# Deeper gather prefetch for the expert blocks: four row buffers, three blocks ahead, in both MoE layers

A Trainium2 kernel in raw Bass, reviewed for correctness before it was run.

## The reference

~~~python
import numpy as np
import jax
import jax.numpy as jnp
def _softmax(x, axis=-1):
    return jax.nn.softmax(x, axis=axis)
def _gelu(x):
    return jax.nn.gelu(x, approximate=True)
def _silu(x):
    return jax.nn.silu(x)
def _sigmoid(x):
    return jax.nn.sigmoid(x)
def _layernorm(x, axis=-1, eps=1e-05):
    m = jnp.mean(x, axis=axis, keepdims=True)
    v = jnp.var(x, axis=axis, keepdims=True)
    return (x - m) / jnp.sqrt(v + eps)
def _scatter_add(tgt, idx, src, axis=0):
    return tgt.at[idx].add(src)
def _segment_sum(src, seg, n):
    return jax.ops.segment_sum(src, seg, n)
kernel_name = 'mk_metaformer_d2_conv_nhwc1024_r4_0cff22'
def setup_inputs(seed: int=0):
    np.random.seed(seed)
    _w = jnp.asarray
    def _rec_inputs():
        import jax
        import jax.numpy as jnp
        _gk = jax.random.key(seed)
        x = -0.0002221 + 1 * jax.random.normal(jax.random.fold_in(_gk, 1), (4, 24, 16, 256), jnp.float32)
        return x
    x = _rec_inputs()
    def _L0_conv_setup():
        import jax, jax.numpy as jnp
        import numpy as np
        DIM = 256
        NUM_HEADS = 16
        HEAD_DIM = DIM // NUM_HEADS
        key = jax.random.key(seed)
        k_x, k_qkv, k_proj, k_b = jax.random.split(key, 4)
        B, N, P, C = (4, 24, 16, DIM)
        x = jax.random.normal(k_x, (B, N, P, C), dtype=jnp.float32)
        s = 1.0 / np.sqrt(C)
        W_qkv = jax.random.uniform(k_qkv, (C, 3 * C), minval=-s, maxval=s, dtype=jnp.float32)
        W_proj = jax.random.uniform(k_proj, (C, C), minval=-s, maxval=s, dtype=jnp.float32)
        b_proj = jax.random.uniform(k_b, (C,), minval=-s, maxval=s, dtype=jnp.float32)
        return {'x': x, 'W_qkv': W_qkv, 'W_proj': W_proj, 'b_proj': b_proj}
    _L0_conv_all = _L0_conv_setup()
    _L0_conv_in = {k: v for k, v in _L0_conv_all.items() if k in ('W_qkv', 'W_proj', 'b_proj')}
    del _L0_conv_all
    def _L0_ffn_setup():
        import jax, jax.numpy as jnp
        import numpy as np
        B, S, D, F, E, K = (4, 512, 256, 1024, 8, 2)
        key = jax.random.key(seed)
        ks = jax.random.split(key, 6)
        sc = 0.02
        return {'x': jax.random.normal(ks[0], (B, S, D), jnp.float32), 'gate_w': jax.random.normal(ks[1], (D, E), jnp.float32) * sc, 'gate_b': jnp.zeros((E,), jnp.float32), 'w1': jax.random.normal(ks[2], (E, D, F), jnp.float32) * sc, 'b1': jnp.zeros((E, F), jnp.float32), 'w2': jax.random.normal(ks[3], (E, F, D), jnp.float32) * sc, 'b2': jnp.zeros((E, D), jnp.float32)}
    _L0_ffn_all = _L0_ffn_setup()
    _L0_ffn_in = {k: v for k, v in _L0_ffn_all.items() if k in ('gate_w', 'gate_b', 'w1', 'b1', 'w2', 'b2')}
    del _L0_ffn_all
    def _L1_conv_setup():
        import jax, jax.numpy as jnp
        import numpy as np
        DIM = 256
        NUM_HEADS = 16
        HEAD_DIM = DIM // NUM_HEADS
        key = jax.random.key(seed)
        k_x, k_qkv, k_proj, k_b = jax.random.split(key, 4)
        B, N, P, C = (4, 24, 16, DIM)
        x = jax.random.normal(k_x, (B, N, P, C), dtype=jnp.float32)
        s = 1.0 / np.sqrt(C)
        W_qkv = jax.random.uniform(k_qkv, (C, 3 * C), minval=-s, maxval=s, dtype=jnp.float32)
        W_proj = jax.random.uniform(k_proj, (C, C), minval=-s, maxval=s, dtype=jnp.float32)
        b_proj = jax.random.uniform(k_b, (C,), minval=-s, maxval=s, dtype=jnp.float32)
        return {'x': x, 'W_qkv': W_qkv, 'W_proj': W_proj, 'b_proj': b_proj}
    _L1_conv_all = _L1_conv_setup()
    _L1_conv_in = {k: v for k, v in _L1_conv_all.items() if k in ('W_qkv', 'W_proj', 'b_proj')}
    del _L1_conv_all
    def _L1_ffn_setup():
        import jax, jax.numpy as jnp
        import numpy as np
        S, B, H = (512, 4, 256)
        I = 672
        E = 8
        TOP_K = 2
        key = jax.random.key(seed)
        ks = jax.random.split(key, 6)
        scale = 0.02
        return {'hidden_states': jax.random.normal(ks[0], (S, B, H), jnp.float32), 'router_w': jax.random.normal(ks[1], (H, E), jnp.float32) * scale, 'W1': jax.random.normal(ks[2], (E, H, 2 * I), jnp.float32) * scale, 'b1': jax.random.normal(ks[3], (E, 2 * I), jnp.float32) * scale, 'W2': jax.random.normal(ks[4], (E, I, H), jnp.float32) * scale, 'b2': jax.random.normal(ks[5], (E, H), jnp.float32) * scale}
    _L1_ffn_all = _L1_ffn_setup()
    _L1_ffn_in = {k: v for k, v in _L1_ffn_all.items() if k in ('router_w', 'W1', 'b1', 'W2', 'b2')}
    del _L1_ffn_all
    return {'x': x, 'L0_conv_W_qkv': _L0_conv_in['W_qkv'], 'L0_conv_W_proj': _L0_conv_in['W_proj'], 'L0_conv_b_proj': _L0_conv_in['b_proj'], 'L0_ffn_gate_w': _L0_ffn_in['gate_w'], 'L0_ffn_gate_b': _L0_ffn_in['gate_b'], 'L0_ffn_w1': _L0_ffn_in['w1'], 'L0_ffn_b1': _L0_ffn_in['b1'], 'L0_ffn_w2': _L0_ffn_in['w2'], 'L0_ffn_b2': _L0_ffn_in['b2'], 'L1_conv_W_qkv': _L1_conv_in['W_qkv'], 'L1_conv_W_proj': _L1_conv_in['W_proj'], 'L1_conv_b_proj': _L1_conv_in['b_proj'], 'L1_ffn_router_w': _L1_ffn_in['router_w'], 'L1_ffn_W1': _L1_ffn_in['W1'], 'L1_ffn_b1': _L1_ffn_in['b1'], 'L1_ffn_W2': _L1_ffn_in['W2'], 'L1_ffn_b2': _L1_ffn_in['b2']}
def reference(x, L0_conv_W_qkv, L0_conv_W_proj, L0_conv_b_proj, L0_ffn_gate_w, L0_ffn_gate_b, L0_ffn_w1, L0_ffn_b1, L0_ffn_w2, L0_ffn_b2, L1_conv_W_qkv, L1_conv_W_proj, L1_conv_b_proj, L1_ffn_router_w, L1_ffn_W1, L1_ffn_b1, L1_ffn_W2, L1_ffn_b2):
    import jax
    import jax.numpy as jnp
    def _L0_conv_ref(x, W_qkv, W_proj, b_proj):
        import jax, jax.numpy as jnp
        import numpy as np
        DIM = 256
        NUM_HEADS = 16
        HEAD_DIM = DIM // NUM_HEADS
        B, N, P, C = x.shape
        H, hd = (NUM_HEADS, C // NUM_HEADS)
        qkv = (x @ W_qkv).reshape(B, N, P, 3, H, hd)
        q = qkv[..., 0, :, :].mean(axis=2).transpose(0, 2, 1, 3)
        k = qkv[..., 1, :, :].mean(axis=2).transpose(0, 2, 1, 3)
        v = qkv[..., 2, :, :].transpose(0, 3, 1, 4, 2).reshape(B, H, N, hd * P)
        scores = jnp.einsum('bhnd,bhmd->bhnm', q, k) * hd ** (-0.5)
        attn = jax.nn.softmax(scores, axis=-1)
        out = jnp.einsum('bhnm,bhme->bhne', attn, v)
        out = out.reshape(B, H, N, hd, P).transpose(0, 2, 4, 1, 3).reshape(B, N, P, C)
        return out @ W_proj + b_proj
    def _L0_ffn_ref(x, gate_w, gate_b, w1, b1, w2, b2):
        import jax, jax.numpy as jnp
        import numpy as np
        B, S, D, F, E, K = (4, 512, 256, 1024, 8, 2)
        b, s, d = x.shape
        e = gate_w.shape[1]
        xf = x.reshape(-1, d)
        t = xf.shape[0]
        router = jax.nn.softmax(xf @ gate_w + gate_b, axis=-1)
        k_scores, k_idx = jax.lax.top_k(router, K)
        comb = jnp.zeros((t, e), x.dtype).at[jnp.arange(t)[:, None], k_idx].add(k_scores)
        out = jnp.zeros_like(xf)
        for i in range(e):
            h = jax.nn.silu(xf @ w1[i] + b1[i])
            y = h @ w2[i] + b2[i]
            out = out + y * comb[:, i:i + 1]
        return out.reshape(b, s, d)
    def _L1_conv_ref(x, W_qkv, W_proj, b_proj):
        import jax, jax.numpy as jnp
        import numpy as np
        DIM = 256
        NUM_HEADS = 16
        HEAD_DIM = DIM // NUM_HEADS
        B, N, P, C = x.shape
        H, hd = (NUM_HEADS, C // NUM_HEADS)
        qkv = (x @ W_qkv).reshape(B, N, P, 3, H, hd)
        q = qkv[..., 0, :, :].mean(axis=2).transpose(0, 2, 1, 3)
        k = qkv[..., 1, :, :].mean(axis=2).transpose(0, 2, 1, 3)
        v = qkv[..., 2, :, :].transpose(0, 3, 1, 4, 2).reshape(B, H, N, hd * P)
        scores = jnp.einsum('bhnd,bhmd->bhnm', q, k) * hd ** (-0.5)
        attn = jax.nn.softmax(scores, axis=-1)
        out = jnp.einsum('bhnm,bhme->bhne', attn, v)
        out = out.reshape(B, H, N, hd, P).transpose(0, 2, 4, 1, 3).reshape(B, N, P, C)
        return out @ W_proj + b_proj
    def _L1_ffn_ref(hidden_states, router_w, W1, b1, W2, b2):
        import jax, jax.numpy as jnp
        import numpy as np
        S, B, H = (512, 4, 256)
        I = 672
        E = 8
        TOP_K = 2
        s, b, n = hidden_states.shape
        x = hidden_states.reshape(-1, n)
        T = x.shape[0]
        route = (x.astype(jnp.float32) @ router_w).astype(x.dtype)
        w, sel = jax.lax.top_k(route, TOP_K)
        w = jax.nn.softmax(w.astype(jnp.float32), axis=-1).astype(x.dtype)
        cw = jnp.zeros((T, E), x.dtype).at[jnp.arange(T)[:, None], sel].add(w)
        out = jnp.zeros_like(x)
        for e in range(E):
            h = x @ W1[e] + b1[e]
            a, g = jnp.split(h, 2, axis=-1)
            act = a * jax.nn.silu(g)
            out = out + cw[:, e:e + 1] * (act @ W2[e] + b2[e])
        return out.reshape(s, b, n)
    def _gn(v, G=32, eps=1e-05):
        B_, H_, W_, C_ = v.shape
        g = v.reshape(B_, H_, W_, G, C_ // G)
        m = jnp.mean(g, axis=(1, 2, 4), keepdims=True)
        s = jnp.var(g, axis=(1, 2, 4), keepdims=True)
        return ((g - m) / jnp.sqrt(s + eps)).reshape(v.shape)
    def _ln_c(v, eps=1e-06):
        m = jnp.mean(v, axis=-1, keepdims=True)
        s = jnp.var(v, axis=-1, keepdims=True)
        return (v - m) / jnp.sqrt(s + eps)
    def _ln_t(v, eps=1e-05):
        m = jnp.mean(v, axis=-1, keepdims=True)
        s = jnp.var(v, axis=-1, keepdims=True)
        return (v - m) / jnp.sqrt(s + eps)
    def _to_tokens(v):
        B_, H_, W_, C_ = v.shape
        return v.reshape(B_, H_ * W_, C_)
    def _from_tokens(t, like):
        return t.reshape(like.shape)
    x = x + _L0_conv_ref(_ln_c(x), L0_conv_W_qkv, L0_conv_W_proj, L0_conv_b_proj)
    t = _to_tokens(x)
    t = t + _L0_ffn_ref(_ln_t(t), L0_ffn_gate_w, L0_ffn_gate_b, L0_ffn_w1, L0_ffn_b1, L0_ffn_w2, L0_ffn_b2)
    x = _from_tokens(t, x)
    x = x + _L1_conv_ref(_ln_c(x), L1_conv_W_qkv, L1_conv_W_proj, L1_conv_b_proj)
    t = _to_tokens(x)
    t = t + _L1_ffn_ref(_ln_t(t), L1_ffn_router_w, L1_ffn_W1, L1_ffn_b1, L1_ffn_W2, L1_ffn_b2)
    x = _from_tokens(t, x)
    return x
_drawn_inputs = setup_inputs
def setup_inputs(seed=0):
    import zlib
    import numpy as np
    out = dict(_drawn_inputs(seed))
    spreads = {'L0_ffn_gate_b': (0.0, 0.355), 'L0_ffn_b1': (0.0, 0.8), 'L0_ffn_b2': (0.0, 0.308)}
    factors = {'L1_ffn_router_w': 2.743,
     'L1_ffn_W1': 2.911,
     'L1_ffn_b1': 8.0,
     'L1_ffn_W2': 2.91,
     'L1_ffn_b2': 3.914}
    for name, (base, spread) in spreads.items():
        noise = np.random.default_rng([zlib.crc32(name.encode()), seed]).standard_normal(out[name].shape)
        drawn = base * np.exp(spread * noise) if base else spread * noise
        out[name] = jnp.asarray(drawn.astype(out[name].dtype))
    for name, factor in factors.items():
        out[name] = (out[name] * factor).astype(out[name].dtype)
    return out
~~~

## The kernel before

This version passed the check below.

Parts that the change does not touch are left out, as marked.

~~~python
from contextlib import ExitStack
import concourse.bass as bass
from concourse import mybir
F32 = mybir.dt.float32
F32R = mybir.dt.float32r
BF16 = mybir.dt.bfloat16
F16 = mybir.dt.float16
I32 = mybir.dt.int32
ALU = mybir.AluOpType
ACT = mybir.ActivationFunctionType
AX = mybir.AxisListType
P = 128
B, N, PIX, C = 4, 24, 16, 256
BN = B * N
TOKENS = B * N * PIX
TILES = TOKENS // P
KC = C // P
HEADS, HD = 16, 16
HPH = P // HD
GROUP = 4
HGROUPS = HEADS // GROUP
NPT = P // PIX
E, TOPK = 8, 2
PAIRS = TILES * TOPK
ACT_TILES = 8
MAX_BLOCKS = (TOKENS * TOPK + E * (P - 1)) // P
MIN_BLOCKS = TOKENS * TOPK // P
TABLE = MAX_BLOCKS + 3
TAB = MAX_BLOCKS + MAX_BLOCKS % 2
ROW_CHUNKS = 4
BUSY_LOAD, BUSY_TOP, BUSY_LIST, BUSY_GATHER, BUSY_LAST, BUSY_CHUNK = 18, 28, 16, 12, 4, 5
XT_BANKS = (2, 3, 7, 0, 1, 4)
EARLY_PAIRS = (1, 2)
FOLD_PAIR = 1
HELD_SPLIT = 10
SLOTS = 3
SEED_ROWS = 4
V_BANKS = (6, 7, 4)
FOLD_MM, FOLD = 3, 7
PIECES = 4
NEG = -1.0e30
BIG_ROW = 4096
GROUPS = PAIRS // 2
TO_BLOCK = 1.5 * 2.0 ** 30
class Ffn:
    def __init__(self, wide, full, tail, first_tiles, chunk):
        self.wide, self.full, self.tail, self.chunk, self.chunks = wide, full, tail, chunk, wide // chunk
        self.kt = full + int(tail > 0)
        self.hidden = full * P + tail
        self.tiles = (slice(0, first_tiles), slice(first_tiles, self.kt))
        self.seed_wide = wide + (0 if tail else C)
FFN = [Ffn(wide=1024, full=8, tail=0, first_tiles=4, chunk=512), Ffn(wide=1344, full=5, tail=32, first_tiles=2, chunk=336)]
STACK_LOW, STACK_BIAS_LOW, STACK_ROWS = 64, 96, 98
WORDS = [KC * f.wide + f.kt * C for f in FFN]
SLOT_WORDS = max(WORDS)
SEED_WIDE = max(f.seed_wide for f in FFN)
LN_EPS = (1e-6, 1e-5)
class LayerSems:
    def __init__(self, sem, L):
# ... lines 60 to 100 left out
        self.gathered = sem(f"gathered_{L}")
        self.gcol = sem(f"gcol_{L}")
        self.scol = sem(f"scol_{L}")
        self.xT_mm = sem(f"xT_mm_{L}")
        self.xT_hi = sem(f"xT_hi_{L}")
        self.xT_lo = sem(f"xT_lo_{L}")
# ... lines 107 to 113 left out
        if FFN[L].tail:
            self.bias_hot = sem(f"bias_hot_{L}")
        else:
            self.gated = sem(f"gated_{L}")
        self.e_sb = sem(f"e_sb_{L}")
# ... lines 119 to 125 left out
def metaformer(nc, x, conv_w, ffn_w, out):
    with ExitStack() as ctx:
        def sb(name, shape, dt=F32):
            return ctx.enter_context(nc.sbuf_tensor(name, shape, dt))
        def sem(name):
            return ctx.enter_context(nc.semaphore(name))
        banks = ctx.enter_context(nc.psum_tensor("banks", [P, 8, 512], F32))
# ... lines 133 to 136 left out
        with nc.sbuf_tensor("seed_rows", [P, SEED_ROWS * SEED_WIDE], F32) as seed_rows:
# ... lines 138 to 142 left out
        with nc.sbuf_tensor("region_a", [P, 4096], F32) as region_a:
            pass
        with nc.sbuf_tensor("onehot_blk", [P, GROUPS, 4, TAB, 2], BF16) as onehot_blk:
# ... lines 146 to 153 left out
        with nc.sbuf_tensor("region_b", [P, KC * TOKENS], F32) as region_b:
            pass
        expert_io = sb("expert_io", [P, KC * TOKENS - PAIRS * P // 2])
        onehot_row = sb("onehot_row", [P, GROUPS, P, 2], BF16)
        wqkv = sb("wqkv", [P, KC, 3 * C + E])
# ... lines 159 to 188 left out
        b_logit = sb("b_logit", [P, E])
        wprojT = sb("wprojT", [P, KC, C])
        v_logits = sb("v_logits", [BN, PIX, E])
        lg2 = sb("lg2", [P, TILES, E])
        prob8 = sb("prob8", [P, TILES, E])
        past_io = expert_io[:, 2 * C + FFN[1].chunk * 2:]
        cand = past_io[:, 0:TILES * E].rearrange("p (i e) -> p i e", i=TILES)
        m_top = sb("m_top", [P, TOPK, TILES])
# ... lines 197 to 201 left out
        incl = sb("incl", [P, E, TILES])
        place = sb("place", [P, E, TILES])
        slot_of = sb("slot_of", [P, TILES, E])
        term = past_io[:, TILES * E:3 * TILES * E].rearrange("p (k i e) -> p k i e", k=TOPK, e=E)
        padded = sb("padded", [P, E])
        slots_of = sb("slots_of", [P, 1 + E])
        first_slot = sb("first_slot", [P, 1 + E])
        endblk = sb("endblk", [P, E])
        slot_f = sb("slot_f", [P, PAIRS])
        blk_slot = sb("blk_slot", [P, PAIRS])
        less_blk = sb("less_blk", [P, PAIRS], BF16)
        less_row = sb("less_row", [P, PAIRS], BF16)
        blk_cmp = sb("blk_cmp", [1, TABLE, E])
        blk_e = sb("blk_e", [1, 4, TABLE])
        tab_e = sb("tab_e", [1, TABLE], I32)
        tab_pieces = sb("tab_pieces", [1, TABLE], I32)
        tab_blocks = sb("tab_blocks", [1, 1], I32)
        id_sb = sb("id_sb", [P, 2, TAB])
        gather_tab = sb("gather_tab", [P, TABLE], I32)
        scatter_tab = sb("scatter_tab", [P, TABLE], I32)
        gate_tab = sb("gate_tab", [P, TABLE])
        xg = expert_io[:, 0:2 * C]
        y_rows = region_b[:, KC * TOKENS - PAIRS * P // 2:KC * TOKENS - PAIRS * P // 2 + 2 * C]
        silu_g = expert_io[:, 2 * C:2 * C + FFN[1].chunk * 2]
        last_hots = [raw[:, 1, n * TILES * P:(n + 1) * TILES * P].rearrange("p (i t) -> p i t", i=TILES) for n in range(2)]
        last_y = [raw[:, 1, (2 * TILES + 2 * n) * P:][:, 0:C] for n in range(2)]
        last_rel = sb("last_rel", [P, 2, TILES])
        gcol = sb("gcol", [P, 1], I32)
        scol = sb("scol", [P, 4], I32)
        ident = sb("ident", [P, P])
        q_mask = sb("q_mask", [P, HPH])
        in_batch = sb("in_batch", [B, BN], BF16)
        other_batch = sb("other_batch", [B, GROUP, BN], BF16)
        after_or_at = sb("after_or_at", [P, P], BF16)
        ones = sb("ones", [P, P], BF16)
        iota_i = sb("iota_i", [P, P], I32)
        iota = sb("iota", [P, P])
        token_i = sb("token_i", [P, TILES], I32)
        token_id = sb("token_id", [P, TOPK, TILES], F16)
        tile_first = sb("tile_first", [P, TILES])
        less_iota = sb("less_iota", [P, P, 2], BF16)
        scan_keep = sb("scan_keep", [P, E, TILES])
        tie_keep = sb("tie_keep", [P, TILES, E])
        busy_in = sb("busy_in", [P, P], BF16)
        token_blk = onehot_blk[:, :, 0, :, :].bitcast(F16)
        xn_dram = nc.dram_tensor("xn_dram", [TOKENS, C], F32).ap()
        x_logits_dram = nc.dram_tensor("x_logits_dram", [BN * PIX, E], F32).ap()
        mid_dram = nc.dram_tensor("mid_dram", [TOKENS, C], F32).ap()
# ... lines 250 to 278 left out
        def register(b):
            return not isinstance(b, int)
        def after(b, n):
            return register(b) or b >= n
        def y_half(half):
            return y_rows[:, half * C:(half + 1) * C]
        def y_sb(b):
            return y_rows[:, bass.ds((b % 2) * C, C)] if register(b) else y_rows[:, (b % 2) * C:(b % 2 + 1) * C]
        def col(tab, b):
            return tab[:, bass.ds(b, 1)] if register(b) else tab[:, b:b + 1]
        def of_pair(a, j):
            return a[:, j // 2, :, j % 2]
        def pairs_bc(a, n):
            return a.rearrange("p (g r) -> p g r", r=2).unsqueeze(2).to_broadcast([P, a.shape[1] // 2, n, 2])
        def block_count(eng):
            return eng.value_load(tab_blocks[0:1, 0:1], min_val=0, max_val=MAX_BLOCKS - MIN_BLOCKS) + MIN_BLOCKS
        def steps(eng, begin, end_less, blocks, step):
            with eng.Fori(begin, MIN_BLOCKS - end_less) as b:
                step(b)
            with eng.Fori(MIN_BLOCKS - end_less, MAX_BLOCKS - end_less) as b:
                with eng.If(b + end_less < blocks):
                    step(b)
                with eng.Else():
                    eng.nop()
        def block_loop(eng, step, lead, tab=None, gates=None):
            blocks = block_count(eng)
            step(0)
            if gates is not None:
                gates()
            step(1)
            if tab is not None:
                eng.wait_ge(tab, 3)
            steps(eng, 2, lead, blocks, step)
            for n in range(lead, 0, -1):
                step(blocks - n, ahead=False, left=n)
            step(blocks, ahead=False, last=True)
        def piece_range(eng, b):
            if not after(b, 2):
                return None
            return pieces_before(eng, b - 1), pieces_before(eng, b)
        def pieces_before(eng, b):
            return eng.value_load(col(tab_pieces, b - 1), min_val=0, max_val=PIECES * (E - SLOTS))
        def for_pieces(eng, pieces, split):
            if pieces is None:
                return
            first, end = pieces
            def piece(i):
                with eng.If(first + i < end):
                    split(first + i)
                    if i + 1 < PIECES:
                        piece(i + 1)
                with eng.Else():
                    eng.nop()
            piece(0)
        def expert_views(w, L, slot):
            f = FFN[L]
            w1 = w[:, slot, 0:KC * f.wide].rearrange("p (k n) -> p k n", k=KC)
            w2 = w[:, slot, KC * f.wide:KC * f.wide + f.kt * C].rearrange("p (k n) -> p k n", k=f.kt)
            return w1, w2
        def seed_row(L, slot):
            wide = FFN[L].seed_wide
            return seed_rows[:, 0:SEED_ROWS * wide].rearrange("p (s n) -> p s n", s=SEED_ROWS)[:, slot, :]
        def piece_parts(L, q, low):
            tail_words = C if FFN[L].tail else 0
            w = (WORDS[L] - tail_words) // PIECES
            parts = [(slice(0, P), bass.ds((q % PIECES) * w, w))]
            if tail_words:
                n = C // PIECES
                rows = slice(STACK_LOW, STACK_BIAS_LOW + 1) if low else slice(0, STACK_ROWS)
                parts.append((rows, bass.ds((q % PIECES) * n + PIECES * w, n)))
            return parts
        @block.sync
        def _(sp):
# ... lines 352 to 361 left out
            def load_route(L):
                router, router_b = ffn_w[L][0:2]
                sp.dma_start(wroute[:, :, :], router.rearrange("(k p) n -> p k n", p=P)).then_inc(lay[L].route_in, 16)
                sp.dma_start(b_col[:, :], conv_w[L][2].rearrange("(k p) -> p k", p=P), allow_slow_non_contiguous=True).then_inc(lay[L].route_in, 16)
                if router_b is not None:
                    sp.dma_start(broute[:, :], router_b.partition_broadcast(P)).then_inc(lay[L].route_in, 16)
            def load_seed(L, e):
# ... lines 369 to 374 left out
            def seed_loaded():
                sp.wait_ge(seed_dma, 16 * seeds[0])
                sp.sem_inc(seed_in, 1)
            def load_expert(L, e, half):
                f = FFN[L]
                w1, w2 = expert_views(raw, L, half)
                src1 = ffn_w[L][2][e].rearrange("(k p) n -> p k n", p=P)
                src2 = ffn_w[L][4][e][0:f.full * P, :].rearrange("(k p) n -> p k n", p=P)
# ... lines 383 to 391 left out
                for part, (to, src, end) in enumerate(parts):
# ... lines 393 to 397 left out
                    elif 1 <= e <= SLOTS:
                        sp.wait_ge(lay[L].pool_split, PIECES * (e - 1) + pieces)
                    done = part_in[part] if e < SLOTS else raw_dma[half]
                    sp.dma_start(to, src).then_inc(done, 16)
                    if part == PIECES - 1:
                        for to, src in stacked:
                            sp.dma_start(to, src).then_inc(done, 16)
                    if e >= SLOTS:
                        loads[half] += 1 + len(stacked) * (part == PIECES - 1)
                    if e >= SLOTS + 2 and pieces == -(-f.wide // (WORDS[L] // PIECES)):
                        seed_loaded()
            def expert_loaded(L, half):
                sp.wait_ge(raw_dma[half], 16 * loads[half])
                sp.sem_inc(lay[L].raw_ready, 1)
            loads = [0, 0]
# ... lines 413 to 416 left out
            for L in range(2):
# ... lines 418 to 422 left out
                dst = (mid_dram, out_rows)[L].rearrange("(i p) c -> p i c", p=P)
                xn_v = xn_dram.rearrange("(i p) c -> p i c", p=P)
                for g in range(3):
                    sp.wait_ge(s.xn2, 4 * (g + 1))
# ... lines 427 to 451 left out
                if L == 0:
                    sp.wait_ge(s.w_lo, PIECES * E)
                    load_expert(1, 0, 0)
                    sp.wait_ge(s.tab, 2)
                    blocks = block_count(sp)
                    sp.wait_ge(s.gated, blocks)
                    sp.wait_ge(s.added, 16 * (blocks - 2))
                    sp.sem_inc(s.moe_done, 1)
                    load_x(1, mid_dram)
# ... lines 461 to 464 left out
        def _(pool):
# ... lines 466 to 500 left out
            for r in range(2):
                made(pool.tensor_scalar(less_iota[:, :, r], iota[:, :], -1.0, None, ALU.mult))
            if SLOT_WORDS > WORDS[0]:
                made(pool.memset(raw[:, :, WORDS[0]:SLOT_WORDS], 0.0))
            made(pool.memset(gather_tab[:, TAB:TABLE], 0))
            made(pool.memset(one_rows[:, :], 1.0))
            made(pool.memset(scan_keep[:, :, :], 1.0))
# ... lines 508 to 512 left out
            for L in range(2):
                s = lay[L]
                w = WORDS[L] // PIECES
                for q in range(PIECES * SLOTS):
                    e, at = q // PIECES, slice((q % PIECES) * w, (q % PIECES + 1) * w)
                    pool.wait_ge(s.first_hi, q + 1)
                    if q == HELD_SPLIT:
                        pool.wait_ge(x_part, L + 1)
                    if L == 1 and q == 0:
                        pool.wait_ge(last_hot, 4)
                        pool.wait_ge(lay[0].moe_done, 1)
                    if FFN[L].tail and q % PIECES == PIECES - 1:
                        at = slice(at.start, WORDS[L] - C)
                        stack = (slice(STACK_LOW, STACK_BIAS_LOW + 1), slice(WORDS[L] - C, WORDS[L]))
                        pool.wait_ge(s.pool_split, q)
                        made(pool.tensor_tensor(w_hi[stack[0], e, stack[1]], raw[stack[0], 0, stack[1]],
                                                w_hi[stack[0], e, stack[1]].bitcast(F32), ALU.subtract))
                    pool.tensor_tensor(w_lo[:, e, at], raw[:, 0, at], w_hi[:, e, at].bitcast(F32), ALU.subtract
                                       ).then_inc(s.pool_split, 1)
                pool.wait_ge(s.pool_split, PIECES * SLOTS)
                acc = (mid_dram, out_rows)[L]
                pool.wait_ge(s.rows_out, 3 * 16)
                pool.wait_ge(s.tab, 1)
                def gather(b, half):
                    if after(b, 2):
                        pool.wait_ge(s.xT_mm, b - 1)
                        pool.wait_ge(s.gathered, 16 * (b - 1))
                        pool.tensor_copy(gcol[:, :], col(gather_tab, b)).then_inc(s.gcol, 1)
                        pool.wait_ge(s.gcol, b - 1)
                        pool.sem_inc(rows_go, 1)
                    rows = gcol[:, :] if after(b, 2) else gather_tab[:, b:b + 1]
                    pool.indirect_dma_start(out=xg[:, half * C:(half + 1) * C], out_offset=None, in_=xn_dram,
                                            in_offset=bass.IndirectOffsetOnAxis(ap=rows, axis=0)
                                            ).then_inc(s.gathered if after(b, 1) else s.gathered_first, 16)
                def scatter(b, rows, n):
                    pool.tensor_copy(scol[:, n:n + 1], col(scatter_tab, b)).then_inc(s.scol, 1)
                    pool.wait_ge(s.scol, b + 1)
                    pool.wait_ge(s.e_sb, b + 1)
                    if after(b, 1):
                        pool.wait_ge(s.added, 16 * b)
                    pool.sem_inc(rows_go, 1)
                    pool.indirect_dma_start(out=acc, out_offset=bass.IndirectOffsetOnAxis(ap=scol[:, n:n + 1], axis=0),
                                            in_=rows, in_offset=None, bounds_check=TOKENS - 1,
                                            oob_is_err=False, compute_op=ALU.add).then_inc(s.added, 16)
                gather(0, 0)
                gather(1, 1)
                pool.wait_ge(s.store, 3 * 16)
                def step(b, half=0):
                    gather(b + 2, half)
                    if after(b, 1):
                        scatter(b - 1, y_half(1 - half), 1 - half)
                pool.wait_ge(s.tab, 2)
                blocks = block_count(pool)
                step(0)
                pool.wait_ge(s.tab, 3)
                step(1, 1)
                with pool.Fori(2, MIN_BLOCKS - 2, 2) as b:
                    step(b)
                    step(b + 1, 1)
                for n in range(MIN_BLOCKS - 2, MAX_BLOCKS - 1):
                    with pool.If(blocks > n + 1):
                        with pool.If(blocks > n + 2):
                            gather(n + 2, n % 2)
                        with pool.Else():
                            pool.nop()
                        scatter(n - 1, y_half((n - 1) % 2), (n - 1) % 2)
                    with pool.Else():
                        pool.nop()
                if L == 1:
                    for n in range(2):
                        scatter(blocks - 2 + n, last_y[n], 2 + n)
        @block.scalar
        def _(act):
            def high_pieces(L, p, end):
                s, f = lay[L], FFN[L]
                w = WORDS[L] // PIECES
                for q in range(p, end):
                    at = slice((q % PIECES) * w, (q % PIECES + 1) * w)
                    there = (5 if f.tail and q % PIECES == PIECES - 1 else 1) * (q // PIECES + 1)
                    act.wait_ge(part_in[q % PIECES], 16 * (SLOTS * L + there))
                    nc.scalar.copy(w_hi[:, q // PIECES, at], raw[:, 0, at]).then_inc(s.first_hi, 1)
            for L in range(2):
                s, f = lay[L], FFN[L]
                def first_high(p, end):
# ... lines 597 to 707 left out
                def xT_high(b):
                    act.wait_ge(s.xT_mm, b + 1)
                    if after(b, 1):
                        act.wait_ge(s.h_mm, f.chunks * b)
                    nc.scalar.copy(xT_hi[:, :, :], bank[7][:, 0:C].rearrange("p (k s) -> p k s", k=KC)
# ... lines 713 to 715 left out
                def seed(b, e, pair):
                    chunks = slice(2 * pair, 2 * pair + 2)
                    act.wait_ge(seed_in, e + (E * L + 1))
                    if after(b, 1):
                        act.wait_ge((s.h, s.silu)[pair] if L else s.h, 2 * b)
                    nc.scalar.copy(banks[:, chunks, 0:f.chunk], seed_row(L, e % SEED_ROWS)[:, 0:f.wide]
                                   .rearrange("p (c n) -> p c n", c=f.chunks)[:, chunks, :]).then_inc(s.seeded, 1)
                def split(q, b):
                    act.wait_ge(s.e_mm, b - 1)
                    act.wait_ge(s.raw_ready, q // PIECES + 1)
                    for rows, at in piece_parts(L, q, 0):
                        copy = nc.scalar.copy(w_hi[rows, (q // PIECES) % SLOTS, at], raw[rows, (q // PIECES) % 2, at])
                    copy.then_inc(s.w_hi, 1)
                def step(b, ahead=True, last=False, left=0):
                    if after(b, 1):
                        for j in range(2):
                            act.wait_ge(s.hT_mm, 2 * b - 1 + j)
                            if f.tail and not register(b) and b == 1 and j == 1:
                                act.wait_ge(s.bias_hot, 1)
                            if after(b, 2):
                                act.wait_ge(s.e_mm, b - 1)
                            part = f.tiles[j]
# ... lines 738 to 742 left out
                    for j in range(2):
# ... lines 744 to 747 left out
                        if L == 0:
                            if after(b, 1):
                                act.wait_ge(s.hT_mm, 2 * b)
                            nc.scalar.activation(h_sb[:, f.chunk * j:f.chunk * (j + 1)], bank[j][:, 0:f.chunk],
                                                 ACT.Silu).then_inc(s.h, 1)
                        else:
                            if after(b, 1):
                                act.wait_ge(s.h, 2 * b)
                            nc.scalar.activation(silu_g[:, f.chunk * j:f.chunk * (j + 1)], bank[2 + j][:, 0:f.chunk],
# ... lines 757 to 774 left out
                if L == 0:
# ... lines 776 to 781 left out
                    act.wait_ge(fold_mm, FOLD_MM + 2)
                    nc.scalar.copy(wprojT[:, :, :], bank[5][:, :].rearrange("p (k c) -> p k c", k=KC)).then_inc(fold, 1)
        @block.vector
        def _(dve):
# ... lines 786 to 790 left out
            for L in range(2):
# ... lines 792 to 817 left out
                def centre():
                    dve.wait_ge(fold_mm, FOLD_MM * L + 1)
                    dve.wait_ge(s.route_in, 48 if L == 0 else 32)
                    centred = wqkv[:, :, 3 * C:3 * C + E]
                    nc.vector.scalar_tensor_tensor(out=centred, in0=bank[5][:, 0:E].unsqueeze(1).to_broadcast([P, KC, E]),
# ... lines 823 to 940 left out
                def add_projected(j):
# ... lines 942 to 944 left out
                    nc.vector.tensor_tensor(xres_all[:, tiles, :], xres_all[:, tiles, :], banks[:, pair, 0:C + E], ALU.add
                                            ).then_inc(s.attn, 1)
                def top_two(cur, between=None):
                    for k in range(TOPK):
                        chain(nc.vector.tensor_reduce(m_top[:, k, :], cur, AX.X, ALU.max))
# ... lines 950 to 1067 left out
                def gate_bias(b):
# ... lines 1069 to 1072 left out
                    nc.vector.tensor_scalar(gated_bias[:, :], seed_row(L, e % SEED_ROWS)[:, f.wide:f.wide + C],
                                            col(gate_tab, b), None, ALU.mult).then_inc(s.gated, 1)
                    dve.wait_ge(s.gated, b + 1)
                xT_low(0)
# ... lines 1077 to 1106 left out
                def tables(b, ahead, last):
# ... lines 1108 to 1110 left out
                    return pieces
                def step(b, ahead=True, last=False, left=0):
                    if after(b, 1):
                        for j in range(2):
# ... lines 1115 to 1147 left out
                    if after(b, 1):
# ... lines 1149 to 1151 left out
                        else:
                            rows = y_sb(b - 1)
                            if after(b, 3):
                                dve.wait_ge(s.added, 16 * (b - 2))
                        if f.tail:
                            nc.vector.tensor_scalar(rows, bank[6][:, 0:C], col(gate_tab, b - 1), None,
                                                    ALU.mult).then_inc(s.e_sb, 1)
                        else:
                            nc.vector.scalar_tensor_tensor(out=rows, in0=bank[6][:, 0:C],
                                                           scalar=col(gate_tab, b - 1), in1=gated_bias[:, :],
                                                           op0=ALU.mult, op1=ALU.add).then_inc(s.e_sb, 1)
                    if L == 0 and left == 1:
                        gate_bias(b)
                    if ahead and after(b, 2):
                        for_pieces(dve, pieces, split)
                block_loop(dve, step, 1, gates=gates)
        @block.tensor
        def _(pe):
# ... lines 1170 to 1188 left out
            def fold_router(of):
                pe.wait_ge(fold, FOLD * of + 4)
                for k in range(KC):
                    for kd in range(KC):
                        pe.matmul(bank[5][:, k * E:(k + 1) * E], wprojT[:, kd, k * P:(k + 1) * P],
                                  wqkv[:, kd, 3 * C:3 * C + E], start=(kd == 0), stop=(kd == KC - 1))
                for k in range(KC):
# ... lines 1196 to 1202 left out
            for L in range(2):
# ... lines 1204 to 1317 left out
                if L == 0:
                    pe.wait_ge(const_done, 2)
                for n, m in ((0, after_or_at), (1, ones)):
                    for k in range(TOPK):
                        mm = pe.matmul(bank[4][:, n * E * TILES:(n + 1) * E * TILES], m[:, :],
                                       pick[:, k, :, :].rearrange("p i e -> p e i"), start=(k == 0), stop=(k == TOPK - 1))
                    mm.then_inc(s.cnt_mm, 1)
                keep_busy(BUSY_LIST, 0)
                pe.wait_ge(s.hot_blk, 1)
                for j in range(PAIRS):
                    if j % (PAIRS // ROW_CHUNKS) == 0:
                        pe.wait_ge(s.hot_rows, j // (PAIRS // ROW_CHUNKS) + 1)
                    mm = pe.matmul(bank[5][:, 0:TAB], of_pair(onehot_row, j), of_pair(token_blk, j),
                                   start=(j == 0), stop=(j == PAIRS - 1))
                mm.then_inc(s.tab_mm, 1)
                for n in range(4):
                    pe.matmul(bank[n][:, :], busy_in[:, :],
                              busy_in[:, :].unsqueeze(1).to_broadcast([P, 512 // P, P]), start=True, stop=True
                              ).then_inc(swept, 1)
                keep_busy(BUSY_GATHER, 7)
                pe.wait_ge(s.tab, 2)
                def x_transpose(b, half):
                    rows = xg[:, half * C:(half + 1) * C]
                    if after(b, 1):
                        pe.wait_ge(s.gathered, 16 * b)
                        pe.wait_ge(s.xT_lo, b)
                    else:
                        pe.wait_ge(s.gathered_first, 16)
                    for k in range(KC):
                        mm = pe.transpose(bank[7][:, k * P:(k + 1) * P], rows[:, k * P:(k + 1) * P], ident[:, :])
                    mm.then_inc(s.xT_mm, 1)
                order = (0, 1) if L == 0 else (2, 3, 0, 1)
                def expert_of(b):
                    return pe.value_load(col(tab_e, b), min_val=0, max_val=E - 1)
                def first_product(b, e):
                    pe.wait_ge(s.xT_lo, b + 1)
                    pe.wait_ge(s.w_lo, e * PIECES + PIECES)
                    high, _ = expert_views(w_hi, L, e % SLOTS)
                    low, _ = expert_views(w_lo, L, e % SLOTS)
                    for n, c in enumerate(order):
                        if n % 2 == 0:
                            pe.wait_ge(s.seeded, (L + 1) * b + 1 + n // 2)
                        cs = slice(c * f.chunk, (c + 1) * f.chunk)
                        for k in range(KC):
# ... lines 1362 to 1364 left out
                def h_transpose(b):
                    for j in range(2):
                        pe.wait_ge(s.h, 2 * b + 1 + j)
                        if after(b, 1):
                            pe.wait_ge(s.hT_lo, 2 * b - 1 + j)
                        for k in range(f.tiles[j].start, f.tiles[j].stop):
                            rows, o = P, (k - f.tiles[j].start) * P
                            tile = h_sb[:, k * P:(k + 1) * P]
                            if k == f.full:
                                rows = STACK_BIAS_LOW
                                tile = h_sb[:, k * P:k * P + rows]
                            mm = pe.transpose(bank[4 + j][0:rows, o:o + P], tile, ident[:, :])
                        mm.then_inc(s.hT_mm, 1)
                def second_product(b, e):
                    _, high = expert_views(w_hi, L, e % SLOTS)
                    _, low = expert_views(w_lo, L, e % SLOTS)
                    if after(b, 1):
                        pe.wait_ge(s.e_sb, b)
                    for k in range(f.full):
                        for j in range(2):
                            if k == f.tiles[j].start:
                                pe.wait_ge(s.hT_hi, 2 * b + 1 + j)
                        pe.matmul(bank[6][:, 0:C], hT_hi[:, k, :], high[:, k, :], start=(k == 0), stop=False)
                        pe.matmul(bank[6][:, 0:C], hT_hi[:, k, :], low[:, k, :], start=False, stop=False)
                    for k in range(f.full):
                        for j in range(2):
                            if k == f.tiles[j].start:
                                pe.wait_ge(s.hT_lo, 2 * b + 1 + j)
                        mm = pe.matmul(bank[6][:, 0:C], hT_lo[:, k, :], high[:, k, :], start=False, stop=(k == f.kt - 1))
                    if f.tail:
                        mm = pe.matmul(bank[6][:, 0:C], hT_hi[0:STACK_ROWS, f.full, :], high[0:STACK_ROWS, f.full, :],
                                       start=False, stop=True)
                    mm.then_inc(s.e_mm, 1)
                def step(b, half):
                    if after(b, 1):
                        e_old = expert_of(b - 1)
                    e_new = expert_of(b + 1)
                    x_transpose(b + 1, half)
                    if after(b, 1):
                        second_product(b - 1, e_old)
                    h_transpose(b)
                    first_product(b + 1, e_new)
                blocks = block_count(pe)
                e_old, e_last = expert_of(blocks - 2), expert_of(blocks - 1)
                x_transpose(0, 0)
                first_product(0, expert_of(0))
                pe.wait_ge(s.hot_blk, 4)
                for j in range(PAIRS):
                    mm = pe.matmul(bank[6][:, 0:3 * TAB], of_pair(onehot_row, j), onehot_blk[:, j // 2, 1:4, :, j % 2],
                                   start=(j == 0), stop=(j == PAIRS - 1))
                mm.then_inc(s.tab_mm, 1)
                step(0, 1)
                pe.wait_ge(s.tab, 3)
                step(1, 0)
                with pe.Fori(2, MIN_BLOCKS - 2, 2) as b:
                    step(b, 1)
                    step(b + 1, 0)
                with pe.Fori(MIN_BLOCKS - 2, MAX_BLOCKS, 2) as b:
                    for n in range(2):
                        with pe.If(b + n + 1 < blocks):
                            step(b + n, 1 - n)
                        with pe.Else():
                            pe.nop()
                def last_rows(j, n):
                    for i in range(2):
                        mm = pe.matmul(bank[XT_BANKS[j]][:, i * C:(i + 1) * C], last_hots[n][:, 2 * j + i, :], last_y[n],
                                       start=(n == 0 and i == 0), stop=(n == 1 and i == 1))
                    return mm
                second_product(blocks - 2, e_old)
                h_transpose(blocks - 1)
                if L == 0:
                    pe.wait_ge(last_hot, 2)
                    pe.wait_ge(s.e_sb, blocks - 1)
                    for j in range(EARLY_PAIRS[0]):
                        last_rows(j, 0)
                else:
                    keep_busy(BUSY_LAST, 3)
                second_product(blocks - 1, e_last)
                if L == 0:
                    for j in range(*EARLY_PAIRS):
                        last_rows(j, 0)
                    column_sums(lay[1].route_in, 32)
                    pe.wait_ge(last_hot, 4)
                    pe.wait_ge(s.e_sb, blocks)
                    for j in range(6):
                        if j >= EARLY_PAIRS[1]:
# ... lines 1451 to 1457 left out
_INS = ['x', 'L0_conv_W_qkv', 'L0_conv_W_proj', 'L0_conv_b_proj', 'L0_ffn_gate_w', 'L0_ffn_gate_b', 'L0_ffn_w1',
        'L0_ffn_b1', 'L0_ffn_w2', 'L0_ffn_b2', 'L1_conv_W_qkv', 'L1_conv_W_proj', 'L1_conv_b_proj',
        'L1_ffn_router_w', 'L1_ffn_W1', 'L1_ffn_b1', 'L1_ffn_W2', 'L1_ffn_b2']
def kernel(**inputs):
    import numpy as _np
    import concourse.bacc as _bacc
    from concourse import mybir as _mybir
    from concourse.bass_utils import run_bass_kernel_spmd as _run
    nc = _bacc.Bacc("TRN2", target_bir_lowering=False, num_devices=1)
    arrays, d = {}, {}
    for name in _INS:
        a = _np.ascontiguousarray(inputs[name])
        arrays[f"in_{name}_dram"] = a
        d[name] = nc.dram_tensor(f"in_{name}_dram", a.shape, _mybir.dt.from_np(a.dtype), kind="ExternalInput").ap()
    out = nc.dram_tensor("out_0_dram", (B, N, PIX, C), _mybir.dt.float32, kind="ExternalOutput").ap()
    conv_w = [(d[f'L{n}_conv_W_qkv'], d[f'L{n}_conv_W_proj'], d[f'L{n}_conv_b_proj']) for n in range(2)]
    ffn_w = [(d['L0_ffn_gate_w'], d['L0_ffn_gate_b'], d['L0_ffn_w1'], d['L0_ffn_b1'], d['L0_ffn_w2'], d['L0_ffn_b2']),
             (d['L1_ffn_router_w'], None, d['L1_ffn_W1'], d['L1_ffn_b1'], d['L1_ffn_W2'], d['L1_ffn_b2'])]
    metaformer(nc, d['x'], conv_w, ffn_w, out)
    r = _run(nc, [arrays], core_ids=[0])
    return r.results[0]["out_0_dram"]
~~~

## The change

The row gather for each expert block is to run three blocks ahead of the tensor engine instead of two, so that its latency is hidden behind more work. The row buffer grows from two slots to four. The two extra slots borrow `wprojT`, which is idle once the router has been folded. The GpSimd and tensor-engine loops are unrolled by four so that each block's slot is a build-time constant, and the tails are re-cut for 24 to 31 blocks.

~~~diff
--- before.py
+++ after.py
@@ -32,8 +32,9 @@
 XT_BANKS = (2, 3, 7, 0, 1, 4)
 EARLY_PAIRS = (1, 2)
 FOLD_PAIR = 1
 HELD_SPLIT = 10
+AHEAD = 3
 SLOTS = 3
 SEED_ROWS = 4
 V_BANKS = (6, 7, 4)
 FOLD_MM, FOLD = 3, 7
@@ -219,9 +220,9 @@
         id_sb = sb("id_sb", [P, 2, TAB])
         gather_tab = sb("gather_tab", [P, TABLE], I32)
         scatter_tab = sb("scatter_tab", [P, TABLE], I32)
         gate_tab = sb("gate_tab", [P, TABLE])
-        xg = expert_io[:, 0:2 * C]
+        xg = [expert_io[:, n * C:(n + 1) * C] for n in range(2)] + [wprojT[:, n, :] for n in range(KC)]
         y_rows = region_b[:, KC * TOKENS - PAIRS * P // 2:KC * TOKENS - PAIRS * P // 2 + 2 * C]
         silu_g = expert_io[:, 2 * C:2 * C + FFN[1].chunk * 2]
         last_hots = [raw[:, 1, n * TILES * P:(n + 1) * TILES * P].rearrange("p (i t) -> p i t", i=TILES) for n in range(2)]
         last_y = [raw[:, 1, (2 * TILES + 2 * n) * P:][:, 0:C] for n in range(2)]
@@ -532,17 +533,18 @@
                 pool.wait_ge(s.pool_split, PIECES * SLOTS)
                 acc = (mid_dram, out_rows)[L]
                 pool.wait_ge(s.rows_out, 3 * 16)
                 pool.wait_ge(s.tab, 1)
-                def gather(b, half):
-                    if after(b, 2):
-                        pool.wait_ge(s.xT_mm, b - 1)
+                def gather(b, slot):
+                    if after(b, AHEAD):
+                        if after(b, 4):
+                            pool.wait_ge(s.xT_mm, b - 3)
                         pool.wait_ge(s.gathered, 16 * (b - 1))
                         pool.tensor_copy(gcol[:, :], col(gather_tab, b)).then_inc(s.gcol, 1)
-                        pool.wait_ge(s.gcol, b - 1)
+                        pool.wait_ge(s.gcol, b - (AHEAD - 1))
                         pool.sem_inc(rows_go, 1)
-                    rows = gcol[:, :] if after(b, 2) else gather_tab[:, b:b + 1]
-                    pool.indirect_dma_start(out=xg[:, half * C:(half + 1) * C], out_offset=None, in_=xn_dram,
+                    rows = gcol[:, :] if after(b, AHEAD) else gather_tab[:, b:b + 1]
+                    pool.indirect_dma_start(out=xg[slot], out_offset=None, in_=xn_dram,
                                             in_offset=bass.IndirectOffsetOnAxis(ap=rows, axis=0)
                                             ).then_inc(s.gathered if after(b, 1) else s.gathered_first, 16)
                 def scatter(b, rows, n):
                     pool.tensor_copy(scol[:, n:n + 1], col(scatter_tab, b)).then_inc(s.scol, 1)
@@ -555,25 +557,28 @@
                                             in_=rows, in_offset=None, bounds_check=TOKENS - 1,
                                             oob_is_err=False, compute_op=ALU.add).then_inc(s.added, 16)
                 gather(0, 0)
                 gather(1, 1)
+                gather(2, 2)
                 pool.wait_ge(s.store, 3 * 16)
-                def step(b, half=0):
-                    gather(b + 2, half)
+                def step(b, n):
+                    gather(b + AHEAD, (n + AHEAD) % 4)
                     if after(b, 1):
-                        scatter(b - 1, y_half(1 - half), 1 - half)
+                        scatter(b - 1, y_half((n - 1) % 2), (n - 1) % 2)
                 pool.wait_ge(s.tab, 2)
                 blocks = block_count(pool)
-                step(0)
+                step(0, 0)
                 pool.wait_ge(s.tab, 3)
                 step(1, 1)
-                with pool.Fori(2, MIN_BLOCKS - 2, 2) as b:
-                    step(b)
-                    step(b + 1, 1)
-                for n in range(MIN_BLOCKS - 2, MAX_BLOCKS - 1):
+                with pool.Fori(2, MIN_BLOCKS - 6, 4) as b:
+                    for n in range(4):
+                        step(b + n, 2 + n)
+                for n in range(MIN_BLOCKS - 6, MIN_BLOCKS - AHEAD):
+                    step(n, n)
+                for n in range(MIN_BLOCKS - AHEAD, MAX_BLOCKS - 1):
                     with pool.If(blocks > n + 1):
-                        with pool.If(blocks > n + 2):
-                            gather(n + 2, n % 2)
+                        with pool.If(blocks > n + AHEAD):
+                            gather(n + AHEAD, (n + AHEAD) % 4)
                         with pool.Else():
                             pool.nop()
                         scatter(n - 1, y_half((n - 1) % 2), (n - 1) % 2)
                     with pool.Else():
@@ -1335,10 +1340,10 @@
                               busy_in[:, :].unsqueeze(1).to_broadcast([P, 512 // P, P]), start=True, stop=True
                               ).then_inc(swept, 1)
                 keep_busy(BUSY_GATHER, 7)
                 pe.wait_ge(s.tab, 2)
-                def x_transpose(b, half):
-                    rows = xg[:, half * C:(half + 1) * C]
+                def x_transpose(b, slot):
+                    rows = xg[slot]
                     if after(b, 1):
                         pe.wait_ge(s.gathered, 16 * b)
                         pe.wait_ge(s.xT_lo, b)
                     else:
@@ -1394,13 +1399,13 @@
                     if f.tail:
                         mm = pe.matmul(bank[6][:, 0:C], hT_hi[0:STACK_ROWS, f.full, :], high[0:STACK_ROWS, f.full, :],
                                        start=False, stop=True)
                     mm.then_inc(s.e_mm, 1)
-                def step(b, half):
+                def step(b, slot):
                     if after(b, 1):
                         e_old = expert_of(b - 1)
                     e_new = expert_of(b + 1)
-                    x_transpose(b + 1, half)
+                    x_transpose(b + 1, slot)
                     if after(b, 1):
                         second_product(b - 1, e_old)
                     h_transpose(b)
                     first_product(b + 1, e_new)
@@ -1414,16 +1419,16 @@
                                    start=(j == 0), stop=(j == PAIRS - 1))
                 mm.then_inc(s.tab_mm, 1)
                 step(0, 1)
                 pe.wait_ge(s.tab, 3)
-                step(1, 0)
-                with pe.Fori(2, MIN_BLOCKS - 2, 2) as b:
-                    step(b, 1)
-                    step(b + 1, 0)
-                with pe.Fori(MIN_BLOCKS - 2, MAX_BLOCKS, 2) as b:
-                    for n in range(2):
+                step(1, 2)
+                with pe.Fori(2, MIN_BLOCKS - 2, 4) as b:
+                    for n in range(4):
+                        step(b + n, (3 + n) % 4)
+                with pe.Fori(MIN_BLOCKS - 2, MAX_BLOCKS - 2, 4) as b:
+                    for n in range(4):
                         with pe.If(b + n + 1 < blocks):
-                            step(b + n, 1 - n)
+                            step(b + n, (3 + n) % 4)
                         with pe.Else():
                             pe.nop()
                 def last_rows(j, n):
                     for i in range(2):
~~~

## The check

The check is the build for the chip, then a run in the instruction-level simulator with its race detector on. The run must end, and the outputs must be finite and agree with the reference within bounds. The ways it can end:

A. it passes
B. a data race: two accesses to the same memory (SBUF, PSUM or DRAM) that nothing orders, a PSUM bank conflict among them
C. a semaphore race: a wait that different increments can meet, or an increment or clear that is not ordered with a wait and can change what the wait sees
D. deadlock or hang: instructions wait on each other for ever, whether the build finds the cycle, the simulator stops, or the run times out
E. NaN or inf turns up in an output or on the way
F. wrong values: finite, but they differ from the reference by more than the check allows
G. a read of memory that was never written or still holds another tile's data, or an access out of bounds
H. the build refuses the kernel: no space, an operand or instruction that the hardware rules do not allow, or a check of the builder such as low-precision accumulation
I. the chip stops the program with an error

## The review, before the run

The sizes are TOKENS = 1536, MIN_BLOCKS = 24, MAX_BLOCKS = 31, TABLE = 34 and AHEAD = 3.

**Completion semaphore of the gathers (least trusted).**
- Three gathers are now issued back to back: `gather(0, 0)`, `gather(1, 1)`, `gather(2, 2)`. The block inside `if after(b, AHEAD)` is skipped for all three, so nothing waits between them.
- Their increments go to `s.gathered if after(b, 1) else s.gathered_first`. Gather 0 has its own semaphore, but gathers 1 and 2 both add 16 to `s.gathered` while both are in flight.
- The tensor engine's `x_transpose(1, 1)` waits `pe.wait_ge(s.gathered, 16 * b)`, which is 16. The total from the two gathers is 32, so gather 2's increments, or a mixture of both, can meet that wait while `xg[1]` is still being written.
- The Trainium skill's DMA page describes this hazard: two DMAs in flight on one semaphore let a partial wait pass early, and sharing a queue does not order their completions.
- Before the change, gather 2 first waited `s.gathered >= 16`. Only gather 1 could then meet the PE's wait, and `gathered_first` separated the one concurrent pair.
- Elsewhere the visible code keeps this discipline. `seed_loaded` waits for the full count before `sem_inc(seed_in, 1)`, and `part_in` has one semaphore per piece.
- No other line closes the gap. The PE waits for `s.tab` and runs block 0 first, which makes a late gather 1 unlikely in time but gives no ordering.

**Later gathers.** Gather 3 waits `16 * (b - 1)` = 32, the total of gathers 1 and 2. From there each gather waits for all earlier ones, so one is in flight at a time. The PE's waits for 32, 48 and so on are unambiguous.

**Slot reuse.** Gather b writes slot b % 4, last read by `x_transpose(b - 4)`, which brings `xT_mm` to b − 3. The wait `s.xT_mm, b - 3` matches. Gather 3 takes a fresh slot and needs no such wait.

**`gcol`.** The first copy is at b = 3 and waits for `b - (AHEAD - 1)` = 1. Overwriting is covered by the wait on gather b − 1.

**GpSimd trips.**
- `Fori(2, 18, 4)` runs b = 2, 6, 10, 14 and covers steps 2 to 17. At b = 2 it issues gather 5 into slot 1 and scatter 1 from half 1, both right.
- Static steps 18 to 20 issue gathers 21 to 23, which always exist.
- The tail n = 21 to 29 issues gather n + 3 only if `blocks > n + AHEAD`, so the last is 30.
- Scatters run to `blocks - 3`. The last two blocks are handled separately as before.

**Tensor trips.** `Fori(2, 22, 4)` covers steps 2 to 21. At b = 2 it transposes block 3 from slot 3. `Fori(22, 29, 4)` runs 22 and 26 and covers 22 to 29, the last step needed for 31 blocks. Blocks 23 and 27 use slot 3, which is right.

**Borrowing `wprojT`.**
- Its visible reader, `fold_router`, precedes the table matmuls in PE order, and GpSimd waits for `s.tab` before gathering.
- ACT rewrites all of it for layer 1 only after `fold_mm` reaches FOLD_MM + 2. The visible PE code puts layer 1's `column_sums` after the last block of layer 0, so every transpose from it is done.
- Hidden lines could hold another use, but none is visible.

**Deadlock.** The new `xT_mm` wait is weaker than the old one, and the PE order is unchanged. No cycle appears.

**Layout, dtype and values.** `wprojT[:, n, :]` is F32 [128, 256], like the old halves. `gather_tab[:, 2:3]` is read after `s.tab >= 1`, as columns 0 and 1 were. The arithmetic is unchanged. The static table index reaches at most 32, below 34.

Values would probably come out right in simulated time. A detector that asks which increments can satisfy the PE's first wait on `s.gathered` should object. It might instead report the unordered write and read of `xg[1]`, or accept the shared queue as an order.

Chances: A 0.15, B 0.09, C 0.69, D 0.02, E 0.01, F 0.01, G 0.01, H 0.02, I 0.00.

Forecast: C

## The result

The version failed with a semaphore race.

~~~text
SemaphoreRace: SP (I-108) waits for semaphore $141 gathered_0 >= 16, which can be met by Pool (I-463) (incremented it to 16) and also by Pool (I-466) (incremented it to 32): on hardware the wait may pass after either.
~~~

## The repair

A later version passed the same check. Against the failing version:

~~~diff
--- before.py
+++ after.py
@@ -529,22 +529,23 @@
                         made(pool.tensor_tensor(w_hi[stack[0], e, stack[1]], raw[stack[0], 0, stack[1]],
                                                 w_hi[stack[0], e, stack[1]].bitcast(F32), ALU.subtract))
                     pool.tensor_tensor(w_lo[:, e, at], raw[:, 0, at], w_hi[:, e, at].bitcast(F32), ALU.subtract
                                        ).then_inc(s.pool_split, 1)
                 pool.wait_ge(s.pool_split, PIECES * SLOTS)
                 acc = (mid_dram, out_rows)[L]
                 pool.wait_ge(s.rows_out, 3 * 16)
                 pool.wait_ge(s.tab, 1)
                 def gather(b, slot):
+                    if after(b, 4):
+                        pool.wait_ge(s.xT_mm, b - 3)
+                    if after(b, 2):
+                        pool.wait_ge(s.gathered, 16 * (b - 1))
                     if after(b, AHEAD):
-                        if after(b, 4):
-                            pool.wait_ge(s.xT_mm, b - 3)
-                        pool.wait_ge(s.gathered, 16 * (b - 1))
                         pool.tensor_copy(gcol[:, :], col(gather_tab, b)).then_inc(s.gcol, 1)
                         pool.wait_ge(s.gcol, b - (AHEAD - 1))
                         pool.sem_inc(rows_go, 1)
                     rows = gcol[:, :] if after(b, AHEAD) else gather_tab[:, b:b + 1]
                     pool.indirect_dma_start(out=xg[slot], out_offset=None, in_=xn_dram,
                                             in_offset=bass.IndirectOffsetOnAxis(ap=rows, axis=0)
                                             ).then_inc(s.gathered if after(b, 1) else s.gathered_first, 16)
                 def scatter(b, rows, n):
                     pool.tensor_copy(scol[:, n:n + 1], col(scatter_tab, b)).then_inc(s.scol, 1)
~~~

## Why

**The fault.** The failing version moved the wait on earlier gathers inside `if after(b, AHEAD):`, and `AHEAD` is 3. Before the change it sat under `if after(b, 2):`, so gather 2 first ran `pool.wait_ge(s.gathered, 16 * (b - 1))`, that is `gathered >= 16`. After the change gathers 0, 1 and 2 skip the block, and GpSimd issues all three with no wait between them:

- `gather(0, 0)` adds 16 to `s.gathered_first`;
- `gather(1, 1)` adds 16 to `s.gathered`;
- `gather(2, 2)` also adds 16 to `s.gathered`.

The choice is made by `s.gathered if after(b, 1) else s.gathered_first`, which separates only gather 0 from the rest.

**How the message comes about.** In the code shown, only gathers with b of 1 or more increment `s.gathered`, by 16 each. Counting from zero, the increment to 16 is the first of these to complete and the increment to 32 is the second. In issue order these are gather 1 and gather 2, so `Pool (I-463)` and `Pool (I-466)` correspond to them.

Both can be in flight at once, so a wait for 16 does not say which one has landed. The message says this: the wait "can be met by" either, and "on hardware the wait may pass after either".

The reported waiter is `SP (I-108)`, on the sync engine. No wait on `gathered` appears in the sync code shown, so that wait is in lines left out, and what it guards cannot be read here. The tensor engine has a wait with the same weakness: `pe.wait_ge(s.gathered, 16 * b)` in `x_transpose`, which is 16 for block 1 and guards the read of `xg[1]`. The run names only the SP wait.

From gather 3 on there is no ambiguity. Gather 3 waits for 32, the full total of gathers 1 and 2, and each later gather waits for all before it.

**The repair.** The lines that remove the fault are

`if after(b, 2):`
`pool.wait_ge(s.gathered, 16 * (b - 1))`

now outside the `AHEAD` block. Gather 2 is issued only after `gathered` has reached 16, and gather 1 alone can bring it there. Every wait for 16, on SP, PE or GpSimd, then has one possible cause. The same holds at 32 and above, since one gather at a time adds to this semaphore.

This is a cure: the second transfer does not start until the first has fully landed. It does not merely hide the report.

The lookahead of three blocks stays. Gather 2 does not wait for `xT_mm`, as it did before the change, so it no longer waits for the tensor engine to consume a buffer. What is given up is the overlap of gathers 1 and 2.

**Lines with no part in it.** Moving `if after(b, 4): pool.wait_ge(s.xT_mm, b - 3)` out one level changes nothing. Any b that satisfies `after(b, 4)` also satisfies `after(b, AHEAD)`, register values included, and the wait still comes first. The `gcol` copy and its wait are unchanged. The four-slot `xg`, the borrowed `wprojT` and the loops unrolled by four are untouched by the repair and passed with it.

**Not settled.** The evidence does not show what SP does after its wait. It also does not show whether the detector would have reported the PE wait had the SP wait been absent. A separate semaphore for gather 2 might also have served, if every later count were adjusted (not run).

## On a chip

It could do harm. The Trainium skill's page "DMA: Bandwidth & Descriptors" says a DMA's 16 counts come from engines that finish independently, and that two DMAs in flight on one semaphore can let a wait pass before the first has landed, which was seen on trn2 as stale partitions. By the code, block 1's transpose could then read rows of `xg[1]` not yet written; the work the tensor engine does first makes that unlikely in time, and no chip run is shown.

## The review in hindsight

The review was right, in letter and in cause. The step that decided it was to ask which gathers skip the guarded block after the threshold rose from 2 to `AHEAD`, and then which semaphore each one increments: "nothing waits between them" led, in its words, to "gathers 1 and 2 both add 16 to `s.gathered` while both are in flight." Comparing this with the old code, where gather 2 waited for `s.gathered >= 16`, showed that the ordering had been lost and was not simply implied elsewhere. It also kept the later gathers apart, showing that 32 is an unambiguous total.

It expected the objection at the tensor engine's first wait in `x_transpose`. The tool named a wait on SP for the same semaphore and value. That wait is in lines left out, so it could not have been named from the code shown.

## What to carry to other kernels

When a prefetch is made deeper, list the transfers that now start before the first wait and the semaphore each one increments. If two of them share a semaphore and any engine waits for the first one's partial count, that wait can be met by the wrong transfer; issuing them from the same queue does not order their completions. Either hold the second until the first has its full count, or give each in-flight transfer its own semaphore, or let every wait take the full total of the transfers in flight. When the threshold of a guard such as `if after(b, 2):` changes, check each wait inside it separately, since buffer reuse and semaphore order may need different thresholds.
